# Expert weight loads issued during attention: each matrix's transfer divided in two, with the maxima waits adjusted

A Trainium2 kernel in raw Bass, reviewed for correctness before it was run.

## The reference

~~~python
import numpy as np
import jax
import jax.numpy as jnp
def _softmax(x, axis=-1):
    return jax.nn.softmax(x, axis=axis)
def _gelu(x):
    return jax.nn.gelu(x, approximate=True)
def _silu(x):
    return jax.nn.silu(x)
def _sigmoid(x):
    return jax.nn.sigmoid(x)
def _layernorm(x, axis=-1, eps=1e-05):
    m = jnp.mean(x, axis=axis, keepdims=True)
    v = jnp.var(x, axis=axis, keepdims=True)
    return (x - m) / jnp.sqrt(v + eps)
def _scatter_add(tgt, idx, src, axis=0):
    return tgt.at[idx].add(src)
def _segment_sum(src, seg, n):
    return jax.ops.segment_sum(src, seg, n)
kernel_name = 'mk_seq_preln_d1_jaxref_r4_531247'
def setup_inputs(seed: int=0):
    np.random.seed(seed)
    _w = jnp.asarray
    def _L0_attn_setup():
        import jax, jax.numpy as jnp
        import numpy as np
        D_MODEL = 256
        NHEAD = 16
        HEAD_DIM = D_MODEL // NHEAD
        key = jax.random.key(seed)
        ks = jax.random.split(key, 5)
        s = 1.0 / np.sqrt(D_MODEL)
        x = jax.random.normal(ks[0], (4, 512, D_MODEL), dtype=jnp.float32)
        W_qkv = jax.random.uniform(ks[1], (D_MODEL, 3 * D_MODEL), jnp.float32, -s, s)
        b_qkv = jax.random.uniform(ks[2], (3 * D_MODEL,), jnp.float32, -s, s)
        W_out = jax.random.uniform(ks[3], (D_MODEL, D_MODEL), jnp.float32, -s, s)
        b_out = jax.random.uniform(ks[4], (D_MODEL,), jnp.float32, -s, s)
        return {'x': x, 'W_qkv': W_qkv, 'b_qkv': b_qkv, 'W_out': W_out, 'b_out': b_out}
    _L0_attn_in = _L0_attn_setup()
    def _L0_ffn_setup():
        import jax, jax.numpy as jnp
        import numpy as np
        B, L, D, H, E, TOP_K = (4, 512, 256, 1024, 8, 2)
        LN_EPS = 1e-05
        key = jax.random.key(seed)
        ks = jax.random.split(key, 8)
        x = jax.random.normal(ks[0], (B, L, D), dtype=jnp.float32)
        gate_w = jax.random.normal(ks[1], (D, E), dtype=jnp.float32) / np.sqrt(D)
        w1 = jax.random.normal(ks[2], (E, D, H), dtype=jnp.float32) / np.sqrt(D)
        b1 = jnp.zeros((E, H), dtype=jnp.float32)
        w2 = jax.random.normal(ks[3], (E, H, D), dtype=jnp.float32) / np.sqrt(H)
        b2 = jnp.zeros((E, D), dtype=jnp.float32)
        gamma = jnp.ones((D,), dtype=jnp.float32)
        beta = jnp.zeros((D,), dtype=jnp.float32)
        return {'x': x, 'gate_w': gate_w, 'w1': w1, 'b1': b1, 'w2': w2, 'b2': b2, 'gamma': gamma, 'beta': beta}
    _L0_ffn_in = _L0_ffn_setup()
    _d = {'L0_attn_x': _L0_attn_in['x'], 'L0_attn_W_qkv': _L0_attn_in['W_qkv'], 'L0_attn_b_qkv': _L0_attn_in['b_qkv'], 'L0_attn_W_out': _L0_attn_in['W_out'], 'L0_attn_b_out': _L0_attn_in['b_out'], 'L0_ffn_gate_w': _L0_ffn_in['gate_w'], 'L0_ffn_w1': _L0_ffn_in['w1'], 'L0_ffn_b1': _L0_ffn_in['b1'], 'L0_ffn_w2': _L0_ffn_in['w2'], 'L0_ffn_b2': _L0_ffn_in['b2'], 'L0_ffn_gamma': _L0_ffn_in['gamma'], 'L0_ffn_beta': _L0_ffn_in['beta']}
    _x0 = _d['L0_attn_x']
    _d['L0_attn_x'] = jax.random.normal(jax.random.fold_in(jax.random.key(seed), 1), (8, 512, 256), dtype=_x0.dtype)
    del _x0
    return _d
def reference(L0_attn_x, L0_attn_W_qkv, L0_attn_b_qkv, L0_attn_W_out, L0_attn_b_out, L0_ffn_gate_w, L0_ffn_w1, L0_ffn_b1, L0_ffn_w2, L0_ffn_b2, L0_ffn_gamma, L0_ffn_beta):
    def _L0_attn_ref(x, W_qkv, b_qkv, W_out, b_out):
        import jax, jax.numpy as jnp
        import numpy as np
        D_MODEL = 256
        NHEAD = 16
        HEAD_DIM = D_MODEL // NHEAD
        B, S, _ = x.shape
        scale = HEAD_DIM ** (-0.5)
        qkv = x @ W_qkv + b_qkv
        qkv = qkv.reshape(B, S, 3, NHEAD, HEAD_DIM)
        q = qkv[:, :, 0].transpose(0, 2, 1, 3)
        k = qkv[:, :, 1].transpose(0, 2, 1, 3)
        v = qkv[:, :, 2].transpose(0, 2, 1, 3)
        scores = jnp.einsum('bhqd,bhkd->bhqk', q, k) * scale
        causal = jnp.triu(jnp.ones((S, S), dtype=bool), k=1)
        scores = jnp.where(causal[None, None], -jnp.inf, scores)
        attn = jax.nn.softmax(scores, axis=-1)
        out = jnp.einsum('bhqk,bhkd->bhqd', attn, v)
        out = out.transpose(0, 2, 1, 3).reshape(B, S, D_MODEL)
        return out @ W_out + b_out
    def _L0_ffn_ref(x, gate_w, w1, b1, w2, b2, gamma, beta):
        import jax, jax.numpy as jnp
        import numpy as np
        B, L, D, H, E, TOP_K = (4, 512, 256, 1024, 8, 2)
        LN_EPS = 1e-05
        residual = x
        mu = jnp.mean(x, axis=-1, keepdims=True)
        var = jnp.mean(jnp.square(x - mu), axis=-1, keepdims=True)
        xn = (x - mu) * jax.lax.rsqrt(var + LN_EPS) * gamma + beta
        probs = jax.nn.softmax(jnp.einsum('bld,de->ble', xn, gate_w), axis=-1)
        w, idx = jax.lax.top_k(probs, TOP_K)
        w = w / jnp.sum(w, axis=-1, keepdims=True)
        cw = jnp.sum(w[..., None] * jax.nn.one_hot(idx, E, dtype=x.dtype), axis=2)
        h = jax.nn.gelu(jnp.einsum('bld,edh->eblh', xn, w1) + b1[:, None, None, :], approximate=False)
        out_e = jnp.einsum('eblh,ehd->ebld', h, w2) + b2[:, None, None, :]
        output = jnp.einsum('ble,ebld->bld', cw, out_e)
        return output + residual
    x = L0_attn_x
    x = x + _L0_attn_ref(_layernorm(x, axis=-1), L0_attn_W_qkv, L0_attn_b_qkv, L0_attn_W_out, L0_attn_b_out)
    x = x + _L0_ffn_ref(_layernorm(x, axis=-1), L0_ffn_gate_w, L0_ffn_w1, L0_ffn_b1, L0_ffn_w2, L0_ffn_b2, L0_ffn_gamma, L0_ffn_beta)
    return x
_drawn_inputs = setup_inputs
def setup_inputs(seed=0):
    import zlib
    import numpy as np
    out = dict(_drawn_inputs(seed))
    spreads = {'L0_ffn_b1': (0.0, 0.314),
     'L0_ffn_b2': (0.0, 0.1),
     'L0_ffn_gamma': (1.0, 0.2),
     'L0_ffn_beta': (0.0, 0.1)}
    factors = {}
    for name, (base, spread) in spreads.items():
        noise = np.random.default_rng([zlib.crc32(name.encode()), seed]).standard_normal(out[name].shape)
        drawn = base * np.exp(spread * noise) if base else spread * noise
        out[name] = jnp.asarray(drawn.astype(out[name].dtype))
    for name, factor in factors.items():
        out[name] = (out[name] * factor).astype(out[name].dtype)
    return out
~~~

## The kernel before

This version passed the check below.

Parts that the change does not touch are left out, as marked.

~~~python
import math
from contextlib import ExitStack
import concourse.bass as bass
import concourse.mybir as mybir
ALU = mybir.AluOpType
ACT = mybir.ActivationFunctionType
AX = mybir.AxisListType
F32 = mybir.dt.float32
F16 = mybir.dt.float16
BF16 = mybir.dt.bfloat16
I32 = mybir.dt.int32
P = 128
NEG = -1.0e30
EPS = 1e-5
class Area:
    def __init__(self, base, start, end):
        self.base, self.at, self.end = base, start, end
    def take(self, words, dt=F32, **dims):
        a, self.at = self.at, self.at + words
        assert self.at <= self.end, (self.at, self.end)
        v = self.base[:, a:a + words]
        if dt != F32:
# ... lines 23 to 41 left out
def build(nc, t):
    B, T, D = t["L0_attn_x"].shape
    E, _, F = t["L0_ffn_w1"].shape
    HD = 16
    H = D // HD
    SCALE = HD ** -0.5
    KC = D // P
    FC = F // P
    TT = T // P
    NT = B * TT
    N = B * T
    HG = 4
    NG = H // HG
    UNITS = B * NG
    TOPK = 2
    TILE = 256
    TC = TILE // P
    LOCAL = N // P
    assert N <= 4096
    ROW = D + E
    PAIR, HALF_ROWS = 2, P // 2
    HQ = HG // PAIR
    STACK, TOPS = 3 * HD, 2
    TOPS_AT = HALF_ROWS - TOPS
    BITS, SHIFT = 11, 13
    EW = 2 * KC * F
    HALF = EW // 4
    LATE = 2
    MIDDLE = range(2, E - LATE)
    EARLY, ROWS_UP = B, 2.0 ** 4
    PARTS = []
# ... lines 73 to 76 left out
    FULL = full
    REST = (N * TOPK - FULL * TILE + E * (P - 1)) // P
    SINGLES = E - 1
    PAIRS = -((SINGLES - REST) // TC)
    PARTS += [(B, PAIRS, FULL, TC), (B, SINGLES, FULL + PAIRS, 1)]
    TILES = FULL + PAIRS + SINGLES
    PART_OF = [i for i, (_, n, _, _) in enumerate(PARTS) for _ in range(n)]
    ALL = len(PARTS) - 2
    CHUNKS = [PARTS[i][3] for i in PART_OF]
    CHUNKS_TO = [sum(CHUNKS[0:j]) for j in range(TILES + 1)]
    WIDTH = [P * c for c in CHUNKS]
    ctx = ExitStack()
    with ctx:
        sems = {}
        def sem(name):
            if name not in sems:
                sems[name] = ctx.enter_context(nc.semaphore(name))
            return sems[name]
        def dram(name, shape, dt):
            return nc.dram_tensor(name, shape, dt).ap()
# ... lines 97 to 105 left out
        weights = ctx.enter_context(nc.sbuf_tensor("weights", [P, E * EW], F32))
        WORDS = 20440
        arena = ctx.enter_context(nc.sbuf_tensor("arena", [P, WORDS], F32))
        banks = ctx.enter_context(nc.psum_tensor("banks", [P, 8, 512], F32))
# ... lines 110 to 125 left out
        running = keep.take(E)
        b1_sb = keep.take(E * FC, e=E, c=FC)
        stat = keep.take(32)
        tops = keep.take(2 * 2 * E, m=2, h=2, e=E)
# ... lines 130 to 135 left out
        column_of = keep.take(TILES, I32)
        b1_now = [keep.take(FC) for _ in range(2)]
        share = keep.take(TC * E, c=TC, e=E)
        weight = [keep.take(TC) for _ in range(2)]
        weight_u = [keep.take(TC) for _ in range(2)]
        HEAD = keep.at
        S_TOP, S_SCALE, S_TMP, S_UNDO = stat[:, 0:8], stat[:, 8:12], stat[:, 16:24], stat[:, 24:28]
        UNDO_1, UNDO_2 = stat[:, 28:29], stat[:, 29:30]
        SCALE_W = [S_SCALE[:, 0:1], S_SCALE[:, 1:2]]
        SCALE_X, SCALE_H = S_SCALE[:, 2:3], S_SCALE[:, 3:4]
        Q_OWN, Q_ALL, Q_TMP, Q_SCALE, Q_UNDO, IN_SCALE = (
            qk_stat[:, a:a + n] for a, n in ((0, 5), (5, 5), (10, 6), (16, 3), (19, 3), (22, 3)))
        EXP_SCALE = qk_stat[:, 25:26]
        a2 = Area(arena, HEAD, WORDS)
        lent = Area(weights, (E - LATE) * EW, E * EW)
        stacks = [[a2.take(HQ * T // 2, F16, h=HQ, t=T) for _ in range(2)] for _ in range(4)]
        q_st, k_st = [pair[0] for pair in stacks], [pair[1] for pair in stacks]
        STACKS_END = a2.at
        PT_AT, PT_LEN = (0, 640, 1024, 512), TT * (TT + 1) // 2 * P
        p_T = [area.take(HG * PT_LEN, h=HG, c=PT_LEN) for area in (lent, a2)]
        V_WIDE, V_LEN = 2 * HG * HD, TT * 2 * HG * HD
        v_one = [area.take(V_LEN) for area in (lent, a2)]
        v_blocks = [x[:, 0:TT * V_WIDE].rearrange("p (t d) -> p t d", t=TT) for x in v_one]
        LENT = -(-(HG * PT_LEN + V_LEN) // HALF)
        assert LENT == late_dram.shape[0] and LENT * HALF == 3 * EW // 2
        o_raw = a2.take(T)
        o_dense = [a2.take(T) for _ in range(KC)]
# ... lines 163 to 169 left out
        W_AT = a2.at
        w_parts = a2.take(EW // 4, F16, s=2, w=F)
        w_high, w_low = w_parts[:, 0, :], w_parts[:, 1, :]
        w_raw = [a2.take(HALF), w_parts.rearrange("p s w -> p (s w)").bitcast(F32)]
        W_END = a2.at
# ... lines 175 to 195 left out
        shares = a2.take(TT * E, t=TT, e=E)
        a1 = Area(weights, MIDDLE.start * EW, MIDDLE.stop * EW)
        x_in = [a1.take(TT * D, t=TT, d=D) for _ in range(4)]
        x_norm = [a1.take(TT * D, t=TT, d=D) for _ in range(2)]
# ... lines 200 to 223 left out
        a5 = Area(arena, STACKS_END, STACKS_END + HG * PT_LEN)
        h_high = a5.take(FC * TILE // 2, F16, c=FC, s=TILE)
        h_low = a5.take(FC * TILE // 2, F16, c=FC, s=TILE)
        b2_all = a5.take(E * D)
        weighed_b2 = [a5.take(TC * D, c=TC, d=D) for _ in range(2)]
# ... lines 229 to 231 left out
        IN_AT = PT_LEN
        W_V_AT = IN_AT + KC * 3 * D
        assert IN_AT >= 3 * D + 3 * D // 2 and W_V_AT + KC * D + P <= HG * PT_LEN
        in_home = p_T[1].rearrange("p h c -> p (h c)")
        w_in = in_home[:, IN_AT:IN_AT + KC * 3 * D].bitcast(F16).rearrange("p (s k n) -> p s k n", s=2, k=KC)
        b1_rows = in_home[0:E * FC, W_V_AT + KC * D:W_V_AT + KC * D + P]
        w_v = in_home[:, W_V_AT:W_V_AT + KC * D].rearrange("p (k n) -> p k n", k=KC)
        x_parts = [x.rearrange("p k t -> p (k t)").bitcast(F16).rearrange("p (s k t) -> p s k t", s=2, k=KC) for x in x_T]
        w_sb = weights[:, :].rearrange("p (e w) -> p e w", e=E)
        w_16 = weights[:, :].bitcast(F16).rearrange("p (e m k s w) -> p e m k s w", e=E, m=2, k=2, s=2)
        matrices = [(e_, m_) for e_ in [*range(E - LATE, E), *range(E - LATE)] for m_ in range(2)]
        pieces = [(e_, m_, k_) for e_ in range(E) for m_ in range(2) for k_ in range(2)]
        late_pieces = pieces[4 * (E - LATE):4 * (E - LATE) + LENT]
        splits = late_pieces + [piece for piece in pieces if piece not in late_pieces]
        W_SPLITS = len(splits)
# ... lines 247 to 253 left out
        def parts_of(i):
            e_, m_, k_ = splits[i]
            return (w_high, w_low) if i < LENT else (w_16[:, e_, m_, k_, 0, :], w_16[:, e_, m_, k_, 1, :])
        UNIT = 48
        M_SLOTS = 5
        COMBOS = 5
        E_USES = [(j, ((h, 0, 0),)) if part == 0 else (j, ((h, 3, 0), (h, 1, P)))
                  for h in range(HQ) for part in range(2) for j in range(PAIR)]
        E_USES += [(j, ((0, 2, 0), (1, 2, 2 * P))) for j in range(PAIR)]
        W_ORDER = (0, 3, 1, 2)
        AHEAD = 2 * M_SLOTS + 1
        TOPS_BY_SCALAR = 3 * NG
        table_of = {}
        def at(tick, stage, n):
            table_of.setdefault(tick, []).append((stage, n))
        for u in range(UNITS):
            base = u * UNIT
            for i in range(COMBOS):
                at(base + (2, 11, 20, 30, 39)[i], "combo", (u, i))
            at(base + 18, "mask", (u, 0))
            at(base + 36, "mask", (u, 1))
            at(base + 45, "mask", (u, 2))
            if u + 1 < UNITS:
                at(base - 9, "top_split", u + 1)
                at(base + 6, "top_turn", u + 1)
                at(base + 10, "top_copy", u + 1)
                at(base + 16, "top_in", u + 1)
            if u + 3 < UNITS:
                at(base - 4, "load_unit", u + 3)
            if u + 1 < UNITS:
                at(base + 54, "load_v", u + 1)
            after = base + UNIT
            for i, kt in enumerate(W_ORDER):
                at(after + (6, 16, 24, 34)[i], "weigh", (u, kt))
            at(after + 41, "copy_o", u)
            late = u >= UNITS - 2
            at(after + 51, "keep_o", u)
            returns = (84, 130, 136, 176, 216) if late else (70, 102, 112, 136 if u % NG else 158, 156)
            if u < 2 * NG:
                returns = (94, 126, 134, 172, 200) if u % NG < 2 else (80, 110, 116, 150, 176)
            at(after + returns[0], "move_o", u)
            at(after + returns[1], "invert", u)
            at(after + returns[2], "keep_inverse", u)
            at(after + returns[3], "move_inverse", u)
            if u % 2 == 1:
                at(after + returns[4], "divide", divmod(u // 2, KC))
        for i in range(len(matrices) - EARLY):
            at(i * 36 + 30, "load_weights", i + EARLY)
            at(i * 36 + 92, "magnitude", (i + EARLY, 0))
            at(i * 36 + 110, "magnitude", (i + EARLY, 1))
        for i in range(EARLY - 2 * LATE):
            for half in range(2):
                at((8, 17, 25, 35, 44, 54, 64, 74)[2 * i + half], "magnitude", (2 * LATE + i, half))
        at(8 * 36 + 78, "find_scales", 0)
        at(8 * 36 + 86, "keep_tops", 0)
        at(8 * 36 + 94, "spread_tops", 0)
        at(8 * 36 + 126, "find_scales_2", 0)
        split_ticks = [426 + UNIT * i for i in range(LENT)]
        split_ticks += [718 + 26 * i for i in range(W_SPLITS - LENT)]
        for i, base in enumerate(split_ticks):
            at(base - (24 if i < LENT else 35), "load_raw", i)
            at(base, "high_weights", i)
            at(base + 9, "low_weights", i)
            if i < LENT:
                at(base + 15, "store_weights", i)
        late_order = sorted(range(LENT), key=lambda i: splits[i][1])
        LATE_FIRST = [splits[i][1] for i in late_order].count(0)
        for i in late_order:
            at(UNITS * UNIT - 4, "load_late", i)
        at(UNITS * UNIT + 3, "gelu_table", 0)
        ranked_at = {}
        for b in range(B):
            base = (b + 1) * NG * UNIT
            at(base + 166, "load_again", b)
            base += 78 if b == B - 1 else 8
            for half in range(2):
                at(base + 175 + 12 * half, "out_proj", (b, half))
                at(base + 181 + 12 * half, "copy_out", (b, half))
                at(base + 193 + 12 * half, "add_out", (b, half))
            for tt in range(TT):
                at(base + 196 + 3 * tt + 9 * (tt // 2), "moments", (b, tt))
            at(base + 218, "variance", b)
            for step in range(2):
                at(base + 220 + 2 * step, "rsqrt", (b, step))
            at(base + 224, "root", b)
            for step in range(2, 5):
                at(base + 232 + 2 * step, "rsqrt", (b, step))
            at(base + 246, "shifts", b)
# ... lines 342 to 379 left out
        TILE_TICKS = 42
# ... lines 381 to 383 left out
        for j in range(-1, TILES):
            base = over + 58 + TILE_TICKS * j
            if j + 1 < TILES:
                at(base - 8, "turn", j + 1)
                at(base + 2, "bias", j + 1)
                at(base + 5, "share", j + 1)
                for c2 in range(FC // 2):
                    at(base + 21 + 5 * c2, "hidden", (j + 1, c2))
                    at(base + 26 + 5 * c2, "gelu", (j + 1, c2))
                    at(base + 29 + 5 * c2, "split_hidden", (j + 1, c2))
                at(base + 46, "weigh_b2", j + 1)
            if j >= 0:
                for p in range(FC // 2):
                    at(base + 1 + 5 * p, "expert_out", (j, p))
                at(base + 25, "make_y", j)
# ... lines 399 to 403 left out
        TURNS, O_BANK = (4, 5, 6), 7
        BANKS_A_UNIT = len(E_USES)
        TAKEN_BY = {"top_turn": "top_copy", "out_proj": "copy_out", "turn_x": "copy_x", "gate": "copy_gate",
# ... lines 407 to 417 left out
        LAST_TURN = max(i for i, use in enumerate(uses) if place_of[use[0]] < place_of[("copy_o", UNITS - 1)])
        SIDE_BANKS = (5, O_BANK)
# ... lines 420 to 473 left out
        MAGNITUDES_AT = [(2, 1), (2, 3), (4, 1), (4, 3), (6, 1), (6, 3), (7, 0), (7, 1)]
        assert len(MAGNITUDES_AT) == 2 * 2 * LATE
        OPEN = B + -AHEAD // (2 * KC)
# ... lines 477 to 479 left out
        def tensor(pe):
# ... lines 481 to 491 left out
            def project(b):
# ... lines 493 to 497 left out
                else:
                    w.wait_ge(sem("w_in_low"), 1)
                    w.wait_ge(sem("x_low"), 2 * b)
                    terms = [(k, w_in[:, wp], x_parts[b % 2][:, xp]) for k in range(KC)
                             for xp, wp in ((0, 0), (0, 1), (1, 0))]
                if b == OPEN:
# ... lines 504 to 540 left out
            def maxima_scores(u, slot, j):
                half = slice(HALF_ROWS * j, HALF_ROWS * j + TOPS_AT)
                bank = max_banks(u, slot)[:, j, :]
                blocks = (((0, 1, 0), (1, 1, 2 * P)) if slot == 4 else ((slot // 2, 3, 0),) if slot % 2 == 0 else
# ... lines 545 to 565 left out
            def scores_T(u, i, number):
                j, blocks = E_USES[i]
                half = slice(HALF_ROWS * j, HALF_ROWS * j + HALF_ROWS)
                if before_use[number] is not None:
                    w.wait_ge(*turn_free(number))
# ... lines 571 to 649 left out
            expert_of = {}
            def expert_weights(j, m_):
                return weights[:, :].bitcast(F16)[:, bass.ds(expert_of[j] * (2 * EW) + m_ * EW, EW)]
            def hidden(j, c2):
                if c2 == 0 and j not in expert_of:
# ... lines 655 to 666 left out
                if j > 0:
                    w.wait_ge(sem("gelu"), FC // 2 * (j - 1) + c2 + 1)
                else:
                    w.wait_ge(*attention_left(1 + c2))
# ... lines 671 to 679 left out
            def expert_out(j, pair):
                w2 = expert_weights(j, 1).rearrange("p (k s c n) -> p k s c n", k=2, s=2, c=FC // 2)
                if j > 0:
                    w.wait_ge(sem("y_made"), j)
# ... lines 684 to 686 left out
                w.wait_ge(sem("late_in1"), 16 * (LENT - LATE_FIRST))
                w.wait_ge(sem("h_low"), FC // 2 * j + pair + 1)
                for c in range(CHUNKS[j]):
                    for f in (2 * pair, 2 * pair + 1):
                        for i, (hp, wp) in enumerate(((h_high, 0), (h_high, 1), (h_low, 0))):
                            m = pe.matmul(bank[:, c * D:(c + 1) * D], hp[:, f, c * P:(c + 1) * P],
                                          w2[:, f // (FC // 2), wp, f % (FC // 2), :],
                                          start=(f == 0 and i == 0 and c == 0), stop=(f, i) == (FC - 1, 2),
                                          skip_group_check=True)
                if pair == FC // 2 - 1:
                    m.then_inc(sem("expert_out"), 1)
                else:
                    m.then_inc(sem("expert_parts"), 1)
            def turn_b1():
                w.wait_ge(sem("b1_in"), 16)
                pe.transpose(banks[:, 2, 0:E * FC], b1_rows, ident[0:E * FC, 0:E * FC]).then_inc(sem("b1_turned"), 1)
            def value_bias():
                w.wait_ge(sem("vectors_in"), 80)
# ... lines 705 to 707 left out
                m.then_inc(sem("value_bias"), 1)
            turn(0)
            for b in range(B):
                project(b)
                if b == 1:
                    turn_b1()
                    value_bias()
            w.wait_ge(sem("x_low"), 2 * (B - 1))
            w.wait_ge(sem("qk_low"), 2 * KC * B)
            w.wait_ge(sem("v_added"), 2 * B)
            for stage, n in timetable:
                if stage == "combo":
                    combo(*n)
                elif stage == "top_turn":
                    top_turn(n)
                elif stage == "weigh":
                    weigh(*n)
                elif stage == "out_proj":
                    out_proj(*n)
                elif stage == "turn_x":
                    turn_x(*n)
                elif stage == "gate":
                    gate(n)
                elif stage == "count":
                    count(n)
                elif stage == "hidden":
                    hidden(*n)
                elif stage == "expert_out":
                    expert_out(*n)
        def scalar(act):
            w = Once(act)
            def load_x(b):
                if b >= 4:
                    w.wait_ge(sem("normed"), b - 3)
                act.dma_start(x_in[b % 4], x_rows(b)).then_inc(sem(f"x_in{b % 4}"), 16)
            def load_weights(e_, m_):
                act.dma_start(
                    w_sb[:, e_, m_ * EW // 2:(m_ + 1) * EW // 2].rearrange("p (c n) -> p c n", c=(KC, FC)[m_]),
                    t[("L0_ffn_w1", "L0_ffn_w2")[m_]][e_].rearrange("(c p) n -> p c n", p=P)).then_inc(
                    sem(f"w_in{m_}{e_}"), 16)
            def normalise(b):
                i = group_of[b]
                col = TT * together[i].index(b)
                w.wait_ge(sem("rows_known"), i + 1)
                if b >= 2:
                    w.wait_ge(sem("x_turned"), 2 * (b - 2) + 2)
                for tt in range(TT):
                    m = act.activation(x_norm[b % 2][:, tt, :], x_in[b % 4][:, tt, :], ACT.Identity,
                                       bias=newton_1[i % 2][3][:, col + tt:col + tt + 1],
                                       scale=newton_1[i % 2][1][:, col + tt:col + tt + 1])
                m.then_inc(sem("normed"), 1)
            def turn(b):
                if b >= 2:
                    w.wait_ge(sem("qk_made"), 2 * KC * (b - 1))
                for k in range(KC):
                    w.wait_ge(sem("x_turned"), 2 * b + k + 1)
                    if b == 0:
                        act.copy(x_T[0][:, k, :], banks[:, (4, 7)[k], :]).then_inc(sem("xT"), 1)
                    else:
                        act.activation(x_parts[b % 2][:, 0, k, :], banks[:, (4, 7)[k], :], ACT.Copy,
                                       scale=ROWS_UP).then_inc(sem("xT"), 1)
            def high_inputs():
                w.wait_ge(sem("qk_scales"), 1)
                w.wait_ge(sem("w_v_turned"), KC)
                for i in range(3):
                    whole = w_v if i == 2 else w_qkv[:, :, i * D:(i + 1) * D]
                    act.activation(w_in[:, 0, :, i * D:(i + 1) * D], whole, ACT.Copy, scale=IN_SCALE[:, i:i + 1]).then_inc(
                        sem("w_in_high"), 1)
            def copy_v(b, half):
                w.wait_ge(sem("v_made"), 2 * b + half + 1)
                if b >= 2:
                    w.wait_ge(sem(f"v_store{b % 2}"), 16 * (b // 2))
                act.activation(v_out[b % 2][:, 2 * half:2 * half + 2, :],
                               banks[:, (4, 7)[half], :].rearrange("p (s n) -> p s n", s=2), ACT.Copy,
                               scale=1.0 if b == 0 else Q_UNDO[:, 2:3]).then_inc(sem("v_added"), 1)
            def store_v(b):
                w.wait_ge(sem("v_added"), 2 * b + 2)
                act.dma_start(v_dram[b].rearrange("(t p) h d -> p t (h d)", p=P),
                              v_out[b % 2]).then_inc(sem(f"v_store{b % 2}"), 16)
            def project(b):
                if b == 0:
# ... lines 789 to 894 left out
            def high_weights(i):
# ... lines 896 to 899 left out
                act.activation(parts_of(i)[0], w_raw[raw_buffer[i]], ACT.Copy, scale=SCALE_W[splits[i][1]]).then_inc(
                    sem("w_high"), 1)
            def load_late(i, e_, m_, k_):
                w.wait_ge(sem("weighed"), TT * (UNITS - 1))
                w.wait_ge(sem("w_stored"), 32 * LENT)
                act.dma_start(w_16[:, e_, m_, k_, :, :], late_dram[i]).then_inc(sem(f"late_in{m_}"), 16)
            def gelu(j, c2):
                r = FC // 2 * j + c2
                w.wait_ge(sem("staged"), j + 1)
                w.wait_ge(sem("hidden"), r + 1)
# ... lines 910 to 931 left out
            turn(0)
            load_x(4)
            for b in range(B):
                if 0 < b and b + 4 < B:
                    load_x(b + 4)
                for i in ((0, 1), (2,), (3,), (4,), (5,), (6,), (7,), ())[b]:
                    load_weights(*matrices[i])
                project(b)
            for stage, n in timetable:
                if stage == "combo":
                    exponentials(*n)
                elif stage == "top_copy":
                    top_copy(n)
                elif stage == "top_in" and n < TOPS_BY_SCALAR:
                    top_in(n)
                elif stage == "copy_o":
                    copy_o(n)
                elif stage == "copy_out":
                    copy_out(*n)
                elif stage == "copy_gate":
                    copy_gate(n)
                elif stage == "copy_count":
                    copy_count(n)
                elif stage == "copy_x":
                    copy_x(*n)
                elif stage == "scale_rows":
                    scale_rows(*n)
                elif stage == "scale_sum":
                    scale_sum(*n)
                elif stage == "gap_exp":
                    gap_exp(n)
                elif stage == "load_weights":
                    w.wait_ge(sem("qk_made"), 2 * KC * B)
                    w.wait_ge(sem("v_added"), 2 * B)
                    w.wait_ge(sem("qk_low"), 2 * KC * B)
                    for c in range(2 * KC):
                        w.wait_ge(*qk_stored(c, B - 2))
                        w.wait_ge(*qk_stored(c, B - 1))
                    for half in range(2):
                        w.wait_ge(sem(f"v_store{half}"), 16 * (B // 2))
                    load_weights(*matrices[n])
                elif stage == "high_weights":
                    high_weights(n)
                elif stage == "load_late":
                    load_late(n, *splits[n])
                elif stage == "gelu_table":
                    act.activation(Q_TMP[:, 0:1], Q_TMP[:, 0:1], ACT.Gelu)
                elif stage == "row_high":
                    split_rows(n)
                elif stage == "gelu":
                    gelu(*n)
                elif stage == "weigh_b2":
                    weigh_b2(n)
        def vector(v):
            w = Once(v)
            own = Steps(sem("vector_steps"))
            def both(out, a, b, op):
                return v.scalar_tensor_tensor(out, a, 1.0, b, ALU.mult, op)
            def numbers():
                w.wait_ge(sem("consts"), 1)
                v.tensor_copy(iota_16, scratch[:, 0:P].bitcast(I32))
                v.memset(running, 0.0)
                v.tensor_copy(prefer, scratch[:, P:P + E].bitcast(I32)).then_inc(sem("numbers"), 1)
            def rsqrt_step(step, s, y_, u_):
                if step == 0:
                    return v.tensor_scalar(y_.bitcast(I32), s.bitcast(I32), 1, None, ALU.logical_shift_right)
                if step == 1:
                    return v.tensor_scalar(y_.bitcast(I32), y_.bitcast(I32), -1.0, float(0x5F3759DF), ALU.mult, ALU.add)
                if step % 3 == 2:
                    return v.scalar_tensor_tensor(u_, y_, -0.5, y_, ALU.mult, ALU.mult)
                if step % 3 == 0:
                    return both(u_, u_, s, ALU.mult)
                return v.scalar_tensor_tensor(y_, u_, 1.5, y_, ALU.add, ALU.mult)
            def know_rows(i):
                group = together[i]
                n = TT * len(group)
                variance_, inverse, rest, minus = (x[:, 0:n] for x in newton_1[i % 2])
                if i >= 2:
                    w.wait_ge(sem("normed"), together[i - 2][-1] + 1)
                for g_, b in enumerate(group):
                    if b == 0:
# ... lines 1013 to 1071 left out
                own.mark(v.scalar_tensor_tensor(EXP_SCALE, Q_UNDO[:, 0:1], SCALE, Q_UNDO[:, 1:2], ALU.mult, ALU.mult))
                for i in range(2):
                    m = v.tensor_scalar(b_qk[:, KC * i:KC * (i + 1)], b_qk[:, KC * i:KC * (i + 1)], Q_SCALE[:, i:i + 1],
                                        None, ALU.mult)
                m.then_inc(sem("qk_scales"), 1)
            def low_inputs():
                for i in range(3):
                    w.wait_ge(sem("w_in_high"), i + 1)
                    own_w = slice(i * D, (i + 1) * D)
                    m = v.scalar_tensor_tensor(w_in[:, 1, :, own_w], w_v if i == 2 else w_qkv[:, :, own_w],
                                               IN_SCALE[:, i:i + 1], w_in[:, 0, :, own_w], ALU.mult, ALU.subtract)
                m.then_inc(sem("w_in_low"), 1)
            def low_rows(b):
                for k in range(KC):
                    w.wait_ge(sem("xT"), 2 * b + k + 1)
                    v.scalar_tensor_tensor(x_parts[b % 2][:, 1, k, :], banks[:, (4, 7)[k], :], ROWS_UP,
                                           x_parts[b % 2][:, 0, k, :], ALU.mult, ALU.subtract).then_inc(sem("x_low"), 1)
            def project(b, following):
                for c in range(2 * KC):
                    number = 2 * KC * b + c
                    low = qk_part[b % 2][c][:, 1, :]
                    if b == 0:
                        w.wait_ge(sem("qk_full"), c + 1)
                        both(low, qk_full[c % 2], qk_part[0][c][:, 0, :], ALU.subtract).then_inc(sem("qk_low"), 1)
                        if c == 0:
                            low_inputs()
                    else:
                        w.wait_ge(sem("qk_high"), number - 2 * KC + 1)
                        v.scalar_tensor_tensor(low, banks[:, 5 + c % 2, :], b_qk[:, c:c + 1], qk_part[b % 2][c][:, 0, :],
                                               ALU.add, ALU.subtract).then_inc(sem("qk_low"), 1)
                    if c == 1 and b + 1 < B:
                        low_rows(b + 1)
                    for _ in range(4):
                        next(following, None)
                    if b >= OPEN and opening[2 * KC * (b - OPEN) + c]:
                        maxima(*opening[2 * KC * (b - OPEN) + c])
                    if (b, c) in MAGNITUDES_AT:
                        magnitude(MAGNITUDES_AT.index((b, c)) // 2, (MAGNITUDES_AT.index((b, c)) % 2,))
            def magnitude(i, halves):
                e_, m_ = matrices[i]
                w.wait_ge(sem(f"w_in{m_}{e_}"), 16)
                for half in halves:
                    a = m_ * EW // 2 + half * EW // 4
                    v.tensor_reduce(tops[:, m_, half, e_:e_ + 1], w_sb[:, e_, a:a + EW // 4], AX.X, ALU.max,
                                    apply_absolute_value=True).then_inc(sem("tops"), 1)
            def find_scales():
                w.wait_ge(sem("vectors_in"), 80)
                w.wait_ge(sem("tops"), 2 * 2 * E)
                v.tensor_reduce(S_TMP[:, 0:2], tops, AX.XY, ALU.max)
                v.tensor_reduce(S_TMP[:, 2:3], gamma, AX.X, ALU.max, apply_absolute_value=True)
                v.tensor_reduce(S_TMP[:, 3:4], beta, AX.X, ALU.max, apply_absolute_value=True)
                v.tensor_reduce(S_TMP[:, 4:5], b1_sb, AX.XY, ALU.max, apply_absolute_value=True).then_inc(sem("own_tops"), 1)
            def find_scales_2():
                w.wait_ge(sem("all_tops"), 16)
                root = math.ceil(math.sqrt(D))
                m = own.mark(v.tensor_reduce(S_TOP[:, 0:5], all_rows_tops.rearrange("p (q c) -> p c q", c=5), AX.X,
                                             ALU.max))
                w.wait_ge(own.sem, m)
                m = own.mark(v.scalar_tensor_tensor(S_TOP[:, 2:3], S_TOP[:, 2:3], float(root), S_TOP[:, 3:4],
                                                    ALU.mult, ALU.add))
                w.wait_ge(own.sem, m)
                m = own.mark(v.scalar_tensor_tensor(S_TOP[:, 3:4], S_TOP[:, 2:3], float(D), S_TOP[:, 0:1],
                                                    ALU.mult, ALU.mult))
                w.wait_ge(own.sem, m)
                m = own.mark(both(S_TOP[:, 3:4], S_TOP[:, 3:4], S_TOP[:, 4:5], ALU.add))
                w.wait_ge(own.sem, m)
                m = own.mark(v.tensor_scalar(S_TMP[:, 0:4].bitcast(I32), S_TOP[:, 0:4].bitcast(I32), 23, None,
                                             ALU.logical_shift_right))
                w.wait_ge(own.sem, m)
                m = own.mark(v.tensor_scalar(S_TMP[:, 0:4].bitcast(I32), S_TMP[:, 0:4].bitcast(I32), 80.0, 200.0,
                                             ALU.max, ALU.min))
                w.wait_ge(own.sem, m)
                own.mark(v.tensor_scalar(S_TMP[:, 4:8].bitcast(I32), S_TMP[:, 0:4].bitcast(I32), -1.0,
                                         float(127 * 2 + 14), ALU.mult, ALU.add))
                m = own.mark(v.tensor_scalar(S_TMP[:, 0:4].bitcast(I32), S_TMP[:, 0:4].bitcast(I32), -14.0, None, ALU.add))
                w.wait_ge(own.sem, m)
                own.mark(v.tensor_scalar(S_SCALE.bitcast(I32), S_TMP[:, 4:8].bitcast(I32), 23, None, ALU.logical_shift_left))
                m = own.mark(v.tensor_scalar(S_UNDO.bitcast(I32), S_TMP[:, 0:4].bitcast(I32), 23, None,
                                             ALU.logical_shift_left))
                w.wait_ge(own.sem, m)
                v.tensor_scalar(gamma, gamma, SCALE_X, None, ALU.mult)
# ... lines 1153 to 1175 left out
            def add_out(b, half):
# ... lines 1177 to 1180 left out
                else:
                    w.wait_ge(sem("v_store1"), 16 * (B // 2))
                own_x = slice(2 * half, 2 * half + 2)
                v.tensor_tensor(x2[:, own_x, :], turned[:, half, :].rearrange("p (s d) -> p s d", s=2), rows[:, own_x, :],
                                ALU.add).then_inc(sem("out_added"), 1)
# ... lines 1186 to 1394 left out
            def stage_bias(j):
                if j >= 2:
                    w.wait_ge(sem("gelu"), FC // 2 * (j - 1))
                w.wait_ge(sem("laid_out"), PART_OF[j] + 1)
                which = v.value_load(tile_of[0:1, j:j + 1], min_val=0, max_val=E - 1)
                v.tensor_copy(b1_now[j % 2], b1_sb.rearrange("p e c -> p (e c)")[:, bass.ds(which * FC, FC)]).then_inc(
                    sem("staged"), 1)
            def split_rows(b):
# ... lines 1403 to 1420 left out
            def split_hidden(j, c2):
                r = FC // 2 * j + c2
                w.wait_ge(sem("gelu"), r + 1)
                if j > 0:
                    w.wait_ge(sem("expert_out"), j)
                else:
                    w.wait_ge(sem("weighed"), TT * UNITS)
                pair, width = slice(2 * c2, 2 * c2 + 2), slice(0, WIDTH[j])
                m = own.mark(v.tensor_scalar(h_high[:, pair, width], h_32[r % 2][:, :, width], SCALE_H, None, ALU.mult))
                w.wait_ge(own.sem, m)
# ... lines 1431 to 1450 left out
            for b in range(B):
                if b == 2:
                    w.wait_ge(sem("b1_turned"), 1)
                    w.wait_ge(sem("value_bias"), 1)
                    w.wait_ge(sem("vectors_in"), 80)
                    v.tensor_copy(b1_sb.rearrange("p e c -> p (e c)"), banks[:, 2, 0:E * FC])
                    v.tensor_tensor(bias_all, banks[:, 3, 0:D], bias_all, ALU.add).then_inc(sem("bias_made"), 1)
                following = know_rows(group_of[b + 2]) if 0 < b < B - 2 else iter(())
# ... lines 1459 to 1689 left out
        def sync(sp):
# ... lines 1691 to 1762 left out
            def move_inverse(u):
# ... lines 1764 to 1768 left out
                sp.dma_start(o_inverse[k][HG * HD * half:HG * HD * (half + 1), :],
                             inverse_dram[u % 2].unsqueeze(1).broadcast_to([HG, HD, T])).then_inc(
                    sem(f"inverse_moved{u % 2}"), 16)
            def load_raw(i, e_, m_, k_):
                if raw_before[i] is not None:
                    w.wait_ge(sem("w_low"), raw_before[i] + 1)
                elif i > 0:
                    w.wait_ge(sem("w_stored"), 32 * LENT)
                n = (KC, FC)[m_]
                sp.dma_start(
                    w_raw[raw_buffer[i]].rearrange("p (c n) -> p c n", c=n // 2),
                    t[("L0_ffn_w1", "L0_ffn_w2")[m_]][e_].rearrange("(c p) n -> p c n", p=P)[
                        :, k_ * (n // 2):(k_ + 1) * (n // 2), :]).then_inc(sem(f"raw_in{raw_buffer[i]}"), 16)
            def store_weights(i):
# ... lines 1783 to 1793 left out
            def turn_tokens(j):
                w.wait_ge(*gathered_in(j))
                if j >= 2:
                    w.wait_ge(sem("hidden"), FC // 2 * (j - 1))
                else:
                    w.wait_ge(sem("scored_T"), BANKS_A_UNIT * UNITS)
# ... lines 1800 to 1883 left out
_INS = ["L0_attn_x", "L0_attn_W_qkv", "L0_attn_b_qkv", "L0_attn_W_out", "L0_attn_b_out", "L0_ffn_gate_w",
        "L0_ffn_w1", "L0_ffn_b1", "L0_ffn_w2", "L0_ffn_b2", "L0_ffn_gamma", "L0_ffn_beta"]
def kernel(**inputs):
    import numpy as np
# ... lines 1888 to 1891 left out
    for name in _INS:
        a = np.ascontiguousarray(inputs[name])
        arrays[f"in_{name}"] = a
        tensors[name] = nc.dram_tensor(f"in_{name}", a.shape, mybir.dt.from_np(a.dtype), kind="ExternalInput").ap()
    shape = inputs["L0_attn_x"].shape
    tokens, width = shape[0] * shape[1], shape[2]
    tensors["out"] = nc.dram_tensor("out", (tokens + P, width), F32, kind="ExternalOutput").ap()
# ... lines 1899 to 1902 left out
~~~

## The change

During attention, the ACT queue brings the matrices of the four middle experts into the `weights` tensor, one large transfer per matrix. This version sends each matrix as two transfers of half its row chunks, placed 16 ticks apart, so that other DMAs on the shared engines can run between them. Both halves raise the matrix's own semaphore. The Vector engine's maximum search waits for 32 on these matrices and still for 16 on the matrices loaded whole during the projections.

~~~diff
--- before.py
+++ after.py
@@ -297,9 +297,10 @@
             at(after + returns[3], "move_inverse", u)
             if u % 2 == 1:
                 at(after + returns[4], "divide", divmod(u // 2, KC))
         for i in range(len(matrices) - EARLY):
-            at(i * 36 + 30, "load_weights", i + EARLY)
+            for half in range(2):
+                at(i * 36 + 14 + 16 * half, "load_weights", (i + EARLY, half))
             at(i * 36 + 92, "magnitude", (i + EARLY, 0))
             at(i * 36 + 110, "magnitude", (i + EARLY, 1))
         for i in range(EARLY - 2 * LATE):
             for half in range(2):
@@ -744,8 +745,15 @@
                 act.dma_start(
                     w_sb[:, e_, m_ * EW // 2:(m_ + 1) * EW // 2].rearrange("p (c n) -> p c n", c=(KC, FC)[m_]),
                     t[("L0_ffn_w1", "L0_ffn_w2")[m_]][e_].rearrange("(c p) n -> p c n", p=P)).then_inc(
                     sem(f"w_in{m_}{e_}"), 16)
+            def load_half(e_, m_, half):
+                n = (KC, FC)[m_]
+                own_c = slice(half * (n // 2), (half + 1) * (n // 2))
+                act.dma_start(
+                    w_sb[:, e_, m_ * EW // 2:(m_ + 1) * EW // 2].rearrange("p (c n) -> p c n", c=n)[:, own_c, :],
+                    t[("L0_ffn_w1", "L0_ffn_w2")[m_]][e_].rearrange("(c p) n -> p c n", p=P)[:, own_c, :]).then_inc(
+                    sem(f"w_in{m_}{e_}"), 16)
             def normalise(b):
                 i = group_of[b]
                 col = TT * together[i].index(b)
                 w.wait_ge(sem("rows_known"), i + 1)
@@ -968,9 +976,9 @@
                         w.wait_ge(*qk_stored(c, B - 2))
                         w.wait_ge(*qk_stored(c, B - 1))
                     for half in range(2):
                         w.wait_ge(sem(f"v_store{half}"), 16 * (B // 2))
-                    load_weights(*matrices[n])
+                    load_half(*matrices[n[0]], n[1])
                 elif stage == "high_weights":
                     high_weights(n)
                 elif stage == "load_late":
                     load_late(n, *splits[n])
@@ -1108,9 +1116,9 @@
                     if (b, c) in MAGNITUDES_AT:
                         magnitude(MAGNITUDES_AT.index((b, c)) // 2, (MAGNITUDES_AT.index((b, c)) % 2,))
             def magnitude(i, halves):
                 e_, m_ = matrices[i]
-                w.wait_ge(sem(f"w_in{m_}{e_}"), 16)
+                w.wait_ge(sem(f"w_in{m_}{e_}"), 16 if i < EARLY else 32)
                 for half in halves:
                     a = m_ * EW // 2 + half * EW // 4
                     v.tensor_reduce(tops[:, m_, half, e_:e_ + 1], w_sb[:, e_, a:a + EW // 4], AX.X, ALU.max,
                                     apply_absolute_value=True).then_inc(sem("tops"), 1)
~~~

## The check

The check is the build for the chip, then a run in the instruction-level simulator with its race detector on. The run must end, and the outputs must be finite and agree with the reference within bounds. The ways it can end:

A. it passes
B. a data race: two accesses to the same memory (SBUF, PSUM or DRAM) that nothing orders, a PSUM bank conflict among them
C. a semaphore race: a wait that different increments can meet, or an increment or clear that is not ordered with a wait and can change what the wait sees
D. deadlock or hang: instructions wait on each other for ever, whether the build finds the cycle, the simulator stops, or the run times out
E. NaN or inf turns up in an output or on the way
F. wrong values: finite, but they differ from the reference by more than the check allows
G. a read of memory that was never written or still holds another tile's data, or an access out of bounds
H. the build refuses the kernel: no space, an operand or instruction that the hardware rules do not allow, or a check of the builder such as low-precision accumulation
I. the chip stops the program with an error

## The review, before the run

**Counts on `w_in{m}{e}`.** `matrices` lists experts 6, 7, 0, 1, 2, 3, 4, 5 with two matrices each, and `EARLY = B = 8`.
- Indices 0–7 are loaded whole by the tuple `((0, 1), (2,), ... (7,), ())`, which gives one increment of 16. `magnitude` waits for 16 there.
- Indices 8–15 are exactly those of `range(len(matrices) - EARLY)` shifted by `EARLY`. Each gets two `load_half` calls, 32 in all, and `magnitude` waits for `16 if i < EARLY else 32`.
- The calls from `MAGNITUDES_AT` reach only i = 0–3. The loop over `EARLY - 2 * LATE` presumably serves 4–7 and the late loop 8–15, so no index meets the wrong threshold.

**Two DMAs in flight on one semaphore.** By the Trainium skill's page "DMA: Bandwidth & Descriptors", a threshold below the total can be met by a mixture of both transfers' engine completions. Here the only visible wait is 32, the full total, so it means that both halves have landed. Even half 0 of `magnitude` waits for both, which is conservative.

**Shapes.**
- For m = 0, n = KC = 2. The SBUF view is [128, 2, 1024], and `own_c` is 0:1 or 1:2, giving 1024 words.
- For m = 1, n = FC = 8. The view is [128, 8, 256], and `own_c` is 0:4 or 4:8, again 1024 words.
- The DRAM view `"(c p) n -> p c n"` is sliced by the same `own_c`, so source and destination agree. The halves are disjoint and cover the 2048 words of `EW // 2`.
- `c=n` names the pattern's c; the pattern's own n is inferred. There is no clash.

**Reuse of the projection area.** The destinations are experts 2–5, which is area `a1` (`x_in`, `x_norm` and other projection buffers). Half 0 now comes at tick 14 instead of 30, so any protection by ACT's program order between those ticks is lost.
- The explicit waits are unchanged and precede every half: `qk_made`, `qk_low` and `v_added` at their totals, `qk_stored` for B-2 and B-1, and both `v_store` semaphores.
- The first half lands on `x_in[0]` and the second on `x_in[1]`. Their readers are `know_rows` and `normalise`. Both lie upstream of PE transposes, hence of `qk_made`.

**Overwriting later.** `high_weights` writes the split weights over this region with `SCALE_W`. The scales need `tops` at `2 * 2 * E` = 32, one increment per magnitude. All raw loads and their reads therefore come first. `load_raw` reads DRAM again and does not use `w_in`.

**Deadlock.** ACT may now block at tick 14, before its tick-16 `top_in` and its tick-20 `exponentials`.
- PE has already passed `qk_low` and `v_added` at their totals before its first timetable entry.
- The ACT `exponentials` at ticks 2 and 11 follow that PE work.
- What can still be outstanding are projection stores. `store_v` is issued on ACT during projection; the q and k stores likewise belong to the projection phase. None needs ACT work after tick 14.

**Timetable keys.** The entries become tuples `(i + EARLY, half)`. The one visible consumer unpacks them as `load_half(*matrices[n[0]], n[1])`. Other stages already use tuples, and every entry is unique. Loads take no PSUM bank, so the bank rotation derived from the order keeps its relative order.

**Numerics and initialisation.** The bytes loaded and the maxima taken are the same as before.

**Least trusted place.** The unshown part of `a1` and the unshown waiters deserve the least trust. A late reader of `a1` ordered only by ACT work between ticks 14 and 30 would now race, and so would another consumer still waiting for 16. The wait list before the load covers all projection outputs, and every visible use of `w_in` was updated.

Chances: A 93%, B 2.5%, C 1%, D 1.5%, E 0.2%, F 0.6%, G 0.4%, H 0.7%, I 0.1%.

Forecast: A.

## The result

The version passed the check. It also gave the right result on a Trainium2 chip.

## An earlier try

An earlier version of this change failed with a semaphore race:

~~~text
SemaphoreRace: DVE (I-22176) waits for semaphore $183 w_in02 >= 16, which can be met by Activation (I-19116) (incremented it to 16) and also by Activation (I-19125) (incremented it to 32): on hardware the wait may pass after either.
~~~

From that version to this one:

~~~diff
--- before.py
+++ after.py
@@ -293,19 +293,19 @@
                 returns = (94, 126, 134, 172, 200) if u % NG < 2 else (80, 110, 116, 150, 176)
             at(after + returns[0], "move_o", u)
             at(after + returns[1], "invert", u)
             at(after + returns[2], "keep_inverse", u)
             at(after + returns[3], "move_inverse", u)
             if u % 2 == 1:
                 at(after + returns[4], "divide", divmod(u // 2, KC))
         for i in range(len(matrices) - EARLY):
             for half in range(2):
-                at(i * 36 + 26 + 18 * half, "load_weights", (i + EARLY, half))
+                at(i * 36 + 14 + 16 * half, "load_weights", (i + EARLY, half))
             at(i * 36 + 92, "magnitude", (i + EARLY, 0))
             at(i * 36 + 110, "magnitude", (i + EARLY, 1))
         for i in range(EARLY - 2 * LATE):
             for half in range(2):
                 at((8, 17, 25, 35, 44, 54, 64, 74)[2 * i + half], "magnitude", (2 * LATE + i, half))
         at(8 * 36 + 78, "find_scales", 0)
         at(8 * 36 + 86, "keep_tops", 0)
         at(8 * 36 + 94, "spread_tops", 0)
         at(8 * 36 + 126, "find_scales_2", 0)
@@ -1111,20 +1111,20 @@
                         low_rows(b + 1)
                     for _ in range(4):
                         next(following, None)
                     if b >= OPEN and opening[2 * KC * (b - OPEN) + c]:
                         maxima(*opening[2 * KC * (b - OPEN) + c])
                     if (b, c) in MAGNITUDES_AT:
                         magnitude(MAGNITUDES_AT.index((b, c)) // 2, (MAGNITUDES_AT.index((b, c)) % 2,))
             def magnitude(i, halves):
                 e_, m_ = matrices[i]
+                w.wait_ge(sem(f"w_in{m_}{e_}"), 16 if i < EARLY else 32)
                 for half in halves:
-                    w.wait_ge(sem(f"w_in{m_}{e_}"), 16 * (half + 1) if i >= EARLY else 16)
                     a = m_ * EW // 2 + half * EW // 4
                     v.tensor_reduce(tops[:, m_, half, e_:e_ + 1], w_sb[:, e_, a:a + EW // 4], AX.X, ALU.max,
                                     apply_absolute_value=True).then_inc(sem("tops"), 1)
             def find_scales():
                 w.wait_ge(sem("vectors_in"), 80)
                 w.wait_ge(sem("tops"), 2 * 2 * E)
                 v.tensor_reduce(S_TMP[:, 0:2], tops, AX.XY, ALU.max)
                 v.tensor_reduce(S_TMP[:, 2:3], gamma, AX.X, ALU.max, apply_absolute_value=True)
                 v.tensor_reduce(S_TMP[:, 3:4], beta, AX.X, ALU.max, apply_absolute_value=True)
~~~

## Which parts matter

Each of these was run through the same check:

- the change without its part at lines 1112 to 1112 (from `w.wait_ge(sem(f"w_in{m_}{e_}"), 16)`) of the kernel before: failed with a semaphore race ("SemaphoreRace: DVE (I-22176) waits for semaphore $183 w_in02 >= 16, which can be met by Activation (I-19108) (incremented it to 16) and also by Activation (I-19121) (incremented it to 32): on hardware the wait may pass after either.")

## Why

The riskiest place is the pair of transfers that share one semaphore. `load_half` issues two DMAs per matrix from the ACT queue, 16 ticks apart, and both end in `sem(f"w_in{m_}{e_}"), 16`. No shown line makes the second wait for the first, so both can be in flight together.

The Trainium skill's page "DMA: Bandwidth & Descriptors" says that a DMA's increment of 16 is made up of separate engine completions. It also says that a threshold below the sum of two in-flight transfers can be filled by a mixture of both. A value of 16 could therefore be, for example, eight completions from each half. Only 32 means that both halves have landed, and 32 is what `magnitude` now waits for before either reduce: `w.wait_ge(sem(f"w_in{m_}{e_}"), 16 if i < EARLY else 32)`.

The earlier try decides this point. It waited for `16 * (half + 1) if i >= EARLY else 16`, so the first reduce went ahead at 16. The geometry was right: half 0 of `magnitude` reads the `EW // 4` = 1024 words that the first transfer writes, which is one chunk of 1024 for m = 0 and four chunks of 256 for m = 1. The semaphore could not tell the two transfers apart.

The tool refused it at `w_in02 >= 16`, "which can be met by Activation (I-19116)" and also by I-19125. That semaphore belongs to expert 2, m = 0, which is index 8 of `matrices` and the first one split.

The earlier try also used other ticks, 26 and 44. The run without the changed wait keeps ticks 14 and 30, waits for 16 everywhere, and fails on the same semaphore in the same way. The new ticks alone therefore do not cure the race. Whether the old ticks would pass with a wait of 32 was not run.

The threshold must also be 16 for the matrices loaded whole. Indices 0 to 7 get one `load_weights` each during projection and reach only 16; a flat 32 would wait for an increment that no shown line makes (not run). The test `i < EARLY` matches the loop, which splits exactly `i + EARLY`, indices 8 to 15.

The second risk is the reuse of `a1`, experts 2 to 5, which held projection buffers. The first half of expert 2's first matrix covers the words of `x_in[0]` and the second those of `x_in[1]`. Half 0 now comes at tick 14 instead of 30. For the readers that are shown, the order does not rest on the tick: each half passes the same waits first, `w.wait_ge(sem("qk_made"), 2 * KC * B)`, then `v_added`, `qk_low`, `qk_stored` for the last two batches and both `v_store` semaphores. The checker found no data race.

Blocking ACT at tick 14 could have stalled the exponentials behind it if one of these waits had needed later ACT work. The run ended, so none did.

Numerics do not change. The same bytes arrive, and `tops` still gets 16 × 2 = 32 increments, which `find_scales` awaits.

The evidence does not settle whether the split saves time, or whether one semaphore per half would let the first reduce start early. Neither is shown by a run.

## On a chip

This version also gave the right result on a Trainium2 chip, but a correct result on the chip does not cover every order in which the two transfers' engines can finish. That the order is free, and that 32 is the one value that proves both halves landed, rests on the skill page on DMA and on the code's two increments of 16.

## The review in hindsight

The review was right. The deciding step was the paragraph on two DMAs sharing a semaphore: it observed that a threshold below the total can be met by a mixture, and that "the only visible wait is 32, the full total". That is the fault which both failed runs showed when the wait was 16. The count by index, 16 for 0–7 and 32 for 8–15, closed the opposite slip of a wait that is never met.

One step was softer than it needed to be: "The loop over `EARLY - 2 * LATE` presumably serves 4–7". The line `(2 * LATE + i, half)` with `LATE = 2` and `EARLY = 8` gives exactly 4 to 7. The argument on `a1` rightly rested on the waits before the load and not on the new tick.

## What to carry to other kernels

When one DMA is split into two that raise the same semaphore, every wait on that semaphore must move to the new total, unless something makes the second transfer start only after the first has landed or after the first wait has passed; then a wait that needs the first half alone may keep its count. Without such an order, a wait for the first half's share does not mean the first half has landed, even when the halves are issued in order from one queue. Then check which loads were left whole, so that their waits keep the old count.
